# A change to a kernel

A Trainium2 kernel in raw Bass. Each change is traced through the code before it is run; then its result is given, and at the end why.

## The inputs

From the reference program:

~~~python
kernel_name = 'mk_xattn_ffn_d2_seqx_r8_b34d01'
~~~

The reference program's inputs, by name, type and shape:

~~~text
x: float32 [2, 512, 128]
ctx_1024: float32 [2, 77, 128]
L0_xattn_conv_w: float32 [4, 128, 128]
L0_xattn_conv_b: float32 [128]
L0_ffn_router_w: float32 [8, 128]
L0_ffn_router_b: float32 [8]
L0_ffn_W: float32 [8, 128, 256]
L0_ffn_V: float32 [8, 128, 256]
L0_ffn_W_out: float32 [8, 256, 128]
L1_xattn_Wq: float32 [128, 128]
L1_xattn_bq: float32 [128]
L1_xattn_Wk: float32 [128, 128]
L1_xattn_bk: float32 [128]
L1_xattn_Wv: float32 [128, 128]
L1_xattn_bv: float32 [128]
L1_xattn_Wo: float32 [128, 128]
L1_xattn_bo: float32 [128]
L1_ffn_router_w: float32 [160, 128]
L1_ffn_expert_bias: float32 [160]
L1_ffn_w_gate: float32 [160, 64, 128]
L1_ffn_w_down: float32 [160, 128, 64]
L1_ffn_w_gate_shared: float32 [64, 128]
L1_ffn_w_down_shared: float32 [128, 64]
~~~

## The kernel

This version passes the check below. Parts that the changes do not touch are left out, as marked.

~~~python
import concourse.bass as bass
from concourse import mybir
from contextlib import ExitStack
F32 = mybir.dt.float32
F32R = mybir.dt.float32r
BF16 = mybir.dt.bfloat16
ALU = mybir.AluOpType
ACT = mybir.ActivationFunctionType
AX = mybir.AxisListType
P = 128
B, T, C = 2, 512, 77
NT = B * T // P
HALF = 512
EPS = 1e-5
UNITS, RATE = 256, 4
NCONV = (C - RATE) // RATE + 1
CONV_ROWS = NCONV * RATE
E0, HID0, CAPACITY = 8, 256, 256
H, D = 16, 8
GROUPS, HG = 4, 4
STACK = 3 * HG * D
SCALE = D ** -0.5
E1, INTER, TOP, ROUTED_SCALE = 160, 64, 8, 2.5
UNITS0 = 2 * E0
# ... lines 25 to 29 left out
ROW_GROUPS, KT = 4, 4
# ... lines 31 to 52 left out
NSPLIT = _at
# ... lines 54 to 56 left out
RB0, BV, BO, EB = 0, E0, E0 + P, E0 + 2 * P
NROWS = E0 + 2 * P + E1
def build_program(nc, x, ctx, conv_w, conv_b, split_in, consts_in, rows_in, bqk_in, w0_in, sel0_in, w1_in, sel1_in, gate_dram,
                  out):
    stack = ExitStack()
    with stack:
        def sb(name, shape, dt=F32):
            return stack.enter_context(nc.sbuf_tensor(name, shape, dt))
        def sem(name):
            return stack.enter_context(nc.semaphore(name))
        resid = sb("resid", [P, NT, P])
# ... lines 68 to 79 left out
        par_hi = sb("par_hi", [P, NSPLIT], F32R)
# ... lines 81 to 83 left out
        rows = sb("rows", [P, NROWS])
# ... lines 85 to 100 left out
        NE = 8
        gate1 = sb("gate1", [P, 4, NT, E1])
        key1, prob1, rest1 = (gate1[:, i, :, :] for i in range(3))
        last1 = gate1[:, 3, :, :].rearrange("p n e -> p (n e)")
# ... lines 105 to 115 left out
        k3 = sb("k3", [STACK, GROUPS, B, C])
        k3_part = sb("k3_part", [STACK, GROUPS, B, C], F32R)
        stacks = sb("stacks", [P, GROUPS * NT * P + B * H * C], F32R)
        q_stack = stacks[:, 0:GROUPS * NT * P].rearrange("p (g t) -> p g t", g=GROUPS)
        k_stack = stacks[:, GROUPS * NT * P:GROUPS * NT * P + B * H * C].rearrange("p (b h c) -> p b h c", b=B, h=H)
# ... lines 121 to 129 stand in the diff
        prob_parts1 = turned[:, :].bitcast(BF16)[:, 0:3 * NT * BLOCK]\
            .rearrange("p (n g j e) -> p n g j e", n=NT, j=3, e=EC)
        spread = (turned[:, :], more_room[:, :], gate1[:, 2:4, :, :].rearrange("p a n e -> p (a n e)")[:, 0:4 * HALF])
        oT = sb("oT", [P, NT * P])
# ... lines 134 to 146 left out
        down_hi = chunks[2 * NUP:2 * NUP + NDOWN - 1] + [par_hi[:, NT * P:NT * P + HALF]]
# ... lines 148 to 153 left out
        waiting0 = [gated[:, :, :].rearrange(flat3), oT[:, :], silu_more[:, 0, :], silu_more[:, 1, :]]
# ... lines 155 to 158 left out
        h1_hi = [stacks[:, 2 * i * NT * P:(2 * i + 1) * NT * P] for i in range(NH1 - 1)] + [par_hi[:, 0:NT * P]]
        h1_lo = [stacks[:, (2 * i + 1) * NT * P:(2 * i + 2) * NT * P] for i in range(NH1 - 1)] + [par_lo[:, 0:NT * P]]
        shared_h = oT
        q_full = (gated[:, 0, :], gated[:, 1, :], hw[:, 0, :], hw[:, 1, :])
        yT = shifted[:, 0:NT, :].rearrange("p n d -> p (n d)")
        xT = yT
        psum = stack.enter_context(nc.psum_tensor("psum", [P, 8, HALF], F32))
        bank = [psum[:, i, :] for i in range(8)]
        acc = bank[6:8]
        def hi(name, a=0, b=None):
            s, e = SPLIT[name]
            return par_hi[:, s + a:(e if b is None else s + b)]
        def lo(name, a=0, b=None):
            s, e = SPLIT[name]
            return par_lo[:, s + a:(e if b is None else s + b)]
        def full(name):
            return par[:, slice(*SPLIT[name])]
# ... lines 176 to 182 stand in the diff
        conv_loaded = sem("conv_loaded")
        par_loaded = sem("par_loaded")
        par_late_loaded = sem("par_late_loaded")
# ... lines 186 to 191 left out
        dve_step = sem("dve_step")
        pool_step = sem("pool_step")
        var_ready = sem("var_ready")
        std_ready = sem("std_ready")
        xn_ready = sem("xn_ready")
        xT_psum = sem("xT_psum")
# ... lines 198 to 219 left out
        q_lo_ready = sem("q_lo_ready")
        q1_psum = sem("q1_psum")
        q1_hi_ready = sem("q1_hi_ready")
# ... lines 223 to 228 stand in the diff
        q_max_ready = [sem(f"q_max_ready{b}") for b in range(B)]
        scoresT_ready = sem("scoresT_ready")
        exp_done = sem("exp_done")
# ... lines 232 to 237 left out
        proj_done = sem("proj_done")
# ... lines 239 to 278 left out
        y_psum = sem("y_psum")
# ... lines 280 to 290 left out
        l0_silu = sem("l0_silu")
# ... lines 292 to 296 left out
        def unit0(u):
            if u < UNITS0 - 4:
                return divmod(u, 2)
            half, e = divmod(u - (UNITS0 - 4), 2)
            return E0 - 2 + e, half
        def by_part(a):
            return a.rearrange("p (i q) -> p i q", i=2)
# ... lines 304 to 314 stand in the diff
            return a[:, t0:t1, 0:BLOCK].rearrange("p n (g e) -> p n g e", e=EC)
        def period_gates(w):
            r, half, _ = pairs_of(w)
# ... lines 318 to 326 left out
        def pairs_of(w):
            r, i = divmod(w, PER1)
            half, first = divmod(i, 2)
            return r, half, 2 * first
        def load_shifted(eng, b):
# ... lines 332 to 336 left out
            for i, (dst, t, p0, p1, row) in enumerate(pieces):
                if i == 2:
                    eng.wait_ge(rows_zeroed, 2)
                eng.dma_start(dst[p0:p1, t, :], x[b, row:row + p1 - p0, :]).then_inc(shift_loaded, 16)
        block = stack.enter_context(nc.Block())
        @block.sync
        def _(sp):
# ... lines 344 to 347 left out
            sp.wait_ge(zeroed, 1)
            for b in range(B):
                sp.dma_start(addend[UNITS - NCONV - P:P, b * (NT // B) + 1, :],
                             conv_b.unsqueeze(0).broadcast_to([NCONV, P])).then_inc(add_loaded, 16)
                sp.dma_start(addend[T - C - 3 * P:P, b * (NT // B) + 3, :], ctx[b, :, :]).then_inc(add_loaded, 16)
# ... lines 353 to 365 left out
            def spread_gates(r, half):
# ... lines 367 to 375 left out
                for i in range(2):
                    src = rows_of[r % KT - 1, r // KT, i, :, half * HALF:(half + 1) * HALF]
                    sp.dma_start(spread[slot][i * INTER:(i + 1) * INTER, :].rearrange("p (g t) -> p g t", g=ROW_GROUPS),
                                 src.unsqueeze(0).broadcast_to([INTER, ROW_GROUPS, HALF])).then_inc(l1_spread[slot], 16)
# ... lines 380 to 393 left out
            for i, (t0, t1) in enumerate(((0, NT // 2), (NT // 2, NT // 2 + 2), (NT // 2 + 2, NT))):
                sp.wait_ge(out_ready, i + 1)
                sp.dma_start(out.rearrange("b t d -> (b t) d").rearrange("(n p) d -> p n d", p=P)[:, t0:t1, :],
                             resid[:, t0:t1, :]).then_inc(stored, 16)
            sp.wait_ge(stored, 48)
        @block.gpsimd
        def _(pool):
            steps = [0]
            def step(ins):
                steps[0] += 1
                ins.then_inc(pool_step, 1)
                pool.wait_ge(pool_step, steps[0])
            pool.memset(shifted[:, 0:NT, :].rearrange("p (n two) d -> p n two d", two=2)[:, :, 1, :], 0.0)\
                .then_inc(rows_zeroed, 1)
# ... lines 408 to 415 stand in the diff
                    .then_inc(par_lo_ready, 1)
            pool.wait_ge(par_loaded, 16)
            pool.wait_ge(par_hi_ready, 1)
            par_low(0, NEARLY)
            pool.wait_ge(const_loaded, 16)
            pool.tensor_copy(ident_bf[:, :], ident).then_inc(ident_cast, 1)
            pool.tensor_copy(tri_bf[:, :], const[:, TRI:TRI + E0 * E0]).then_inc(ident_cast, 1)
            def split_part(high, low, full, width, done, count):
                pool.tensor_tensor(high, full, const[:, ONES:ONES + 1].broadcast_to([P, width]), ALU.mult)\
                    .then_inc(done, 1)
                pool.wait_ge(done, count + 1)
                pool.tensor_tensor(low, full, high.bitcast(F32), ALU.subtract).then_inc(done, 1)
                pool.wait_ge(done, count + 2)
            def split0_up(r):
                up = slice(0, 2 * HID0)
                pool.wait_ge(l0_loaded[r % 2], 16 * (r // 2 + 1))
                wait(pool, l0_a, 2 * (r - 1))
                split_part(w_hi[r % 2][:, up], w_lo[r % 2][:, up], raw[r % 2][:, up], 2 * HID0, l0_up_split, 2 * r)
            def split0_down(r):
                down = slice(2 * HID0, 3 * HID0)
                wait(pool, l0_down, 2 * (r - 1))
                split_part(w_hi[r % 2][:, down], w_lo[r % 2][:, down], raw[r % 2][:, down], HID0, l0_down_split, 2 * r)
            def split1(r):
                pool.wait_ge(l1_loaded[r % 2], 16 * (r // 2 + 1))
                if r == 0:
                    pool.wait_ge(l0_down, UNITS0)
# ... lines 442 to 448 left out
            def low_weights1(r):
# ... lines 450 to 453 left out
                pool.tensor_tensor(down_lo[r % NDOWN], raw[r % 2][:, HALF:2 * HALF], down_hi[r % NDOWN].bitcast(F32),
                                   ALU.subtract).then_inc(l1_down_split, 2)
            def keys_low():
                low = slice(2 * HG * D, STACK)
                pool.wait_ge(k3_ready, 2 * GROUPS)
                pool.tensor_tensor(k3_part[low, :, :, :], k3[low, :, :, :], k3_part[low, :, :, :].bitcast(F32),
                                   ALU.subtract).then_inc(k3_parted, 1)
# ... lines 461 to 466 left out
            def queries1_low():
                mid = slice(HG * D, 2 * HG * D)
                for g in range(GROUPS):
                    pool.wait_ge(q1_hi_ready, g + 1)
                    pool.wait_ge(q1_full_ready, g + 1)
                    dst = q_stack[mid, g, T:2 * T]
                    pool.tensor_tensor(dst, q_full[g][mid, :], dst.bitcast(F32), ALU.subtract).then_inc(q1_lo_ready, 1)
            def rows_low():
                for half in range(2):
                    cols = slice(half * HALF, (half + 1) * HALF)
                    pool.wait_ge(xT_hi_ready, 4 + half + 1)
                    pool.tensor_tensor(xT_lo[:, cols], xT[:, cols], xT_hi[:, cols].bitcast(F32), ALU.subtract)\
                        .then_inc(xT_lo_ready, 1)
            def gate_rests():
                def rest(k):
                    t0, t1 = GATE_SETS[k]
                    pool.wait_ge(prob_hi_ready, k + 1)
                    pool.tensor_tensor(by_cell(rest1, t0, t1), by_cell(prob1, t0, t1), prob_parts1[:, t0:t1, :, 0, :],
                                       ALU.subtract).then_inc(rest_ready, 1)
                def low(k):
# ... lines 487 to 489 left out
                    pool.tensor_tensor(prob_parts1[:, t0:t1, :, 2, :], by_cell(rest1, t0, t1),
                                       prob_parts1[:, t0:t1, :, 1, :], ALU.subtract).then_inc(prob_low_ready, 1)
                last = len(GATE_SETS) - 1
                rest(0)
                for k in range(1, last + 1):
# ... lines 495 to 501 stand in the diff
            pool.wait_ge(chosen_ready, 1)
            split0_down(0)
            split0_down(1)
# ... lines 505 to 508 left out
            for r in range(2, E0):
                split0_up(r)
                split0_down(r)
# ... lines 512 to 518 stand in the diff
            for r in range(2, NUP):
                split1(r)
            rows_low()
# ... lines 522 to 525 left out
        def _(act):
            def ln_std(n, t0, t1):
                act.wait_ge(var_ready, n)
# ... lines 529 to 531 left out
            def high_half(n, half):
                act.wait_ge(xT_psum, 2 * (n - 1) + half + 1)
                act.activation(xT_hi[:, half * HALF:(half + 1) * HALF], bank[half], ACT.Copy).then_inc(xT_hi_ready, 1)
            def full_then_high(n, count):
                act.wait_ge(xT_psum, 2 * n - 1)
                act.activation(xT[:, 0:HALF], bank[0], ACT.Copy).then_inc(xT_ready[0], 1)
                for half in range(2):
                    act.wait_ge(xT_ready[half], count)
# ... lines 540 to 545 left out
            act.dma_start(rows[:, :], rows_in.broadcast_to([P, NROWS])).then_inc(rows_loaded, 16)
# ... lines 547 to 551 left out
            act.activation(par_hi[:, 0:NEARLY], par[:, 0:NEARLY], ACT.Copy).then_inc(par_hi_ready, 1)
# ... lines 553 to 559 left out
            act.activation(eb_hi[:, :], rows[0:1, EB:EB + E1], ACT.Copy).then_inc(eb_hi_ready, 1)
            act.wait_ge(par_late_loaded, 16)
            act.activation(par_hi[:, NEARLY:NSPLIT], par[:, NEARLY:NSPLIT], ACT.Copy).then_inc(par_hi_ready, 1)
            ln_std(2, 0, NT)
            full_then_high(1, 1)
            for g in range(GROUPS):
                act.wait_ge(k_psum, g // 2 * 2 + 2)
                for part, dst in ((slice(0, STACK), k3_part), (slice(2 * HG * D, STACK), k3)):
                    act.activation(dst[part, g, :, :], bank[2 + g // 2][part, (g % 2) * B * C:(g % 2 + 1) * B * C]
                                   .rearrange("p (b c) -> p b c", b=B),
                                   ACT.Identity, bias=bqk[part, GROUPS + g:GROUPS + g + 1]).then_inc(k3_ready, 1)
            act.preload_act_table(ACT.Silu)
            def silu0(u):
                act.wait_ge(l0_b, u + 1)
                wait(act, l0_gated, u - 1)
                act.activation(by_part(silu0_out[u % 2]), psum[:, 2:4, :], ACT.Silu).then_inc(l0_silu, 1)
            def high0(v):
                act.wait_ge(l0_hw, v + 1)
                wait(act, l0_down, v + 1 - NH0)
                act.activation(h0_hi[v % NH0], weighed0[v % 2], ACT.Copy).then_inc(l0_hi, 1)
            def stack_head(h):
                act.wait_ge(k3_parted, 1)
                act.activation(k_stack[0:STACK, :, h, :], k3_part[:, h // HG, :, :].bitcast(F32), ACT.Copy,
                               scale=const[0:STACK, HMASK + h % HG:HMASK + h % HG + 1]).then_inc(k_stack_ready, 1)
# ... lines 584 to 595 left out
            act.wait_ge(l0_down, UNITS0 - 2)
# ... lines 597 to 599 left out
            v = UNITS0 - 1
            for part in range(2):
                cols = slice(part * HALF, (part + 1) * HALF)
                act.wait_ge(l0_hw, v + part + 1)
                act.activation(h0_hi[v % NH0][:, cols], weighed0[v % 2][:, cols], ACT.Copy).then_inc(l0_hi, 1)
            high_half(2, 0)
            act.wait_ge(l0_down, UNITS0)
            act.activation(yT[:, HALF:2 * HALF], acc[1], ACT.Copy).then_inc(yT_ready[1], 1)
            for g in range(GROUPS):
                act.wait_ge(q_psum, g + 1)
                act.activation(q_stack[0:STACK, g, 0:T], bank[2 + g][0:STACK, :], ACT.Identity,
                               bias=bqk[:, g:g + 1]).then_inc(q_hi_ready, 1)
            def head_exp(i):
                act.wait_ge(scoresT_ready, i + 1)
                wait(act, pv_done, i // HG - 1)
                act.activation(exps[:, i % NE, :], bank[head_bank(i)][0:C, :], ACT.Exp, scale=SCALE).then_inc(exp_done, 1)
# ... lines 616 to 661 stand in the diff
            act.activation(oT[:, T:2 * T], bank[1], ACT.Copy).then_inc(oT_ready[1], 1)
            for half in range(2):
                ln_std_half(3, half)
# ... lines 665 to 742 left out
        def _(dve):
            steps = [0]
            def step(ins):
                steps[0] += 1
                ins.then_inc(dve_step, 1)
                dve.wait_ge(dve_step, steps[0])
# ... lines 749 to 763 left out
            def statistics_half(half):
                statistics(resid, range(half * NT // 2, (half + 1) * NT // 2)).then_inc(var_ready, 1)
# ... lines 766 to 768 left out
            def low_half(n, half):
                cols = slice(half * HALF, (half + 1) * HALF)
# ... lines 771 to 773 left out
            def conv_operand():
                dve.wait_ge(convT_psum, 1)
                dve.wait_ge(zeroed, 2)
                at = UNITS - NCONV - P
# ... lines 778 to 782 left out
            statistics(shifted, range(NT + B)).then_inc(var_ready, 1)
# ... lines 784 to 797 left out
            statistics(resid, with_conv).then_inc(var_ready, 1)
# ... lines 799 to 801 left out
            for half in range(2):
                cols = slice(half * HALF, (half + 1) * HALF)
# ... lines 804 to 812 left out
            def gate0(u, part=slice(0, 2)):
                n, cols = part.stop - part.start, slice(part.start * HALF, part.stop * HALF)
                dve.wait_ge(l0_silu, u + 1)
                dve.wait_ge(l0_a, u + 1)
                dve.tensor_tensor(waiting0[u % NWAIT0][:, cols].rearrange("p (i q) -> p i q", i=n),
                                  silu0_out[u % 2][:, cols].rearrange("p (i q) -> p i q", i=n), psum[:, part, :], ALU.mult)\
                    .then_inc(l0_gated, 1)
            def weigh0(v, part=slice(0, 2)):
                n, cols = part.stop - part.start, slice(part.start * HALF, part.stop * HALF)
                dve.wait_ge(l0_gated, v + part.stop if v == UNITS0 - 1 else v + 1)
                dve.wait_ge(l0_gates, v + 1)
                wait(dve, l0_hi, v - 1)
                wait(dve, l0_lo, v - 1)
                dve.tensor_tensor(weighed0[v % 2][:, cols].rearrange("p (i q) -> p i q", i=n),
                                  waiting0[v % NWAIT0][:, cols].rearrange("p (i q) -> p i q", i=n),
                                  bank[4 + v % 2].unsqueeze(1).broadcast_to([P, n, HALF]), ALU.mult).then_inc(l0_hw, 1)
            def low0(v, part=slice(0, 2)):
                cols = slice(part.start * HALF, part.stop * HALF)
                dve.wait_ge(l0_hi, v + part.start + 1)
                dve.tensor_tensor(h0_lo[v % NH0][:, cols], weighed0[v % 2][:, cols], h0_hi[v % NH0][:, cols].bitcast(F32),
                                  ALU.subtract).then_inc(l0_lo, 1)
            other = lg0_psum.unsqueeze(2).broadcast_to([P, NT, E0, E0])
            own = lg0[:, :, :].unsqueeze(3).broadcast_to([P, NT, E0, E0])
            dve.tensor_tensor(pair_gt[:, :, :, :], other, own, ALU.is_gt)
            step(dve.tensor_tensor(pair_eq[:, :, :, :], other, own, ALU.is_equal))
            flat = "p n a b -> p n (a b)"
            dve.wait_ge(ident_cast, 2)
            step(dve.tensor_tensor(pair_eq[:, :, :, :].rearrange(flat), pair_eq[:, :, :, :].rearrange(flat),
                                   tri_bf[:, :].unsqueeze(1).broadcast_to([P, NT, E0 * E0]), ALU.mult))
            step(dve.tensor_tensor(pair_gt[:, :, :, :], pair_gt[:, :, :, :], pair_eq[:, :, :, :], ALU.add))
            step(dve.tensor_reduce(rank0[:, :, :], pair_gt[:, :, :, :], AX.X, ALU.add))
            dve.tensor_scalar(chosen0[:, :, :], rank0[:, :, :], 2.0, None, ALU.is_lt).then_inc(chosen_ready, 1)
            dve.tensor_scalar(second0[:, :, :], rank0[:, :, :], 1.0, None, ALU.is_equal)
            dve.tensor_scalar(first0[:, :, :], rank0[:, :, :], 0.0, None, ALU.is_equal)
            step(dve.tensor_reduce(top0[:, 0, :], lg0[:, :, :], AX.X, ALU.max))
            step(dve.tensor_tensor(tmp0[:, :, :], lg0[:, :, :], second0[:, :, :], ALU.mult))
# ... lines 849 to 855 stand in the diff
                                  bank[4][0:C, b * P:(b + 1) * P].rearrange("p (h d) -> p h d", h=H),
                                  rows[0:C, BV:BV + P].rearrange("p (h d) -> p h d", h=H), ALU.add).then_inc(v_ready, 1)
            dve.wait_ge(tanh_ready, 1)
            dve.tensor_scalar(top0[:, 4, :], top0[:, 3, :], -0.5, 0.5, ALU.mult, ALU.add)
            step(dve.tensor_scalar(top0[:, 5, :], top0[:, 3, :], 0.5, 0.5, ALU.mult, ALU.add))
            dve.tensor_tensor(first0[:, :, :], first0[:, :, :],
                              top0[:, 4, :].unsqueeze(2).broadcast_to([P, NT, E0]), ALU.mult)
            step(dve.tensor_tensor(second0[:, :, :], second0[:, :, :],
                                   top0[:, 5, :].unsqueeze(2).broadcast_to([P, NT, E0]), ALU.mult))
            step(dve.tensor_tensor(comb0[:, :, :], first0[:, :, :], second0[:, :, :], ALU.add))
            gate0(0)
            dve.wait_ge(place_ready, 1)
            step(dve.scalar_tensor_tensor(comb0[:, :, :], bank[7][:, 0:NT * E0].rearrange("p (n e) -> p n e", n=NT),
                                          float(CAPACITY), comb0[:, :, :], ALU.is_lt, ALU.mult))
            rest = tmp0[:, :, :]
            step(dve.tensor_copy(parts0[:, :, 0, :], comb0[:, :, :]))
            step(dve.tensor_tensor(rest, comb0[:, :, :], parts0[:, :, 0, :], ALU.subtract))
            step(dve.tensor_copy(parts0[:, :, 1, :], rest))
            dve.tensor_tensor(parts0[:, :, 2, :], rest, parts0[:, :, 1, :], ALU.subtract).then_inc(parts0_ready, 1)
# ... lines 875 to 877 left out
            for u in range(2, UNITS0 - 1):
# ... lines 879 to 883 left out
            u = UNITS0 - 1
            parts = (slice(0, 1), slice(1, 2))
            weigh0(u - 1)
            for part in parts:
                gate0(u, part)
            low0(u - 1)
# ... lines 890 to 896 stand in the diff
                weigh0(u, part)
            normalise_half(2, 0)
            for part in parts:
                low0(u, part)
            low_half(2, 0)
            def query_low(g):
                mid = slice(HG * D, 2 * HG * D)
                dve.wait_ge(q_hi_ready, g + 1)
# ... lines 905 to 931 stand in the diff
                dve.wait_ge(pv_turned, n + 1)
                pv = bank[0].rearrange("p (t h d) -> p t h d", t=NT // B, h=HG)
                step(dve.reciprocal(inv[:, n % 2, :, :], pv[:, :, :, D]))
                dve.tensor_tensor(onat[:, t0:t0 + NT // B, g * HG * D:(g + 1) * HG * D].rearrange("p t (h d) -> p t h d", h=HG),
                                  pv[:, :, :, 0:D],
                                  inv[:, n % 2, :, :].unsqueeze(3).broadcast_to([P, NT // B, HG, D]), ALU.mult)\
                    .then_inc(onat_ready, 1)
            def copy_group(n):
# ... lines 940 to 990 stand in the diff
            dve.tensor_copy(xT[:, HALF:2 * HALF], bank[1]).then_inc(xT_ready[1], 1)
            def choose(k):
                t0, t1 = GATE_SETS[k]
# ... lines 994 to 1002 left out
                step(last)
                for t in range(t0, t1):
                    last = dve.match_replace(key1[:, t, :], best1[:, t, :], key1[:, t, :], -3e38)
                step(last)
                step(dve.tensor_scalar(mask1[:, t0:t1, :], key1[:, t0:t1, 0:BLOCK], -1e38, None, ALU.is_lt))
            def keep_chosen(k):
# ... lines 1009 to 1011 left out
                dve.tensor_tensor(parts1[:, t0:t1, :, 0:3 * EC].rearrange("p n c (j e) -> p (n c) j e", e=EC),
                                  prob_parts1[:, t0:t1, :, :, :].rearrange("p n g j e -> p (n g) j e"),
                                  mask1[:, t0:t1, :].rearrange("p n (g e) -> p (n g) e", e=EC).unsqueeze(2)
                                  .broadcast_to(shape), ALU.mult).then_inc(parts1_ready, 1)
# ... lines 1016 to 1029 left out
            def add_shared():
                dve.wait_ge(shared_down, 1)
                for half in range(2):
                    part = resid[:, half * NT // 2:(half + 1) * NT // 2, :]
# ... lines 1034 to 1073 left out
            def outputs(t0, t1, at):
                for t in range(t0, t1):
                    last = dve.scalar_tensor_tensor(resid[:, t, :], bank[at][:, (t % 4) * P:(t % 4 + 1) * P],
                                                    scale1[:, t:t + 1], resid[:, t, :], ALU.mult, ALU.add)
                last.then_inc(out_ready, 1)
            dve.wait_ge(shared_added, 1)
            dve.wait_ge(y_psum, 3)
            outputs(0, NT // 2, 0)
            dve.wait_ge(half_done, 2)
            for i in range(2):
                cols = slice(i * 2 * P, (i + 1) * 2 * P)
                dve.tensor_copy(yT[:, HALF:2 * HALF][:, cols], acc[1][:, cols]).then_inc(last_yT_ready, 1)
# ... lines 1086 to 1089 left out
        def _(pe):
            mm = nc.tensor.matmul
            def three(dst, w, rhs, start, stop):
                (wh, wl), (rh, rl) = w, rhs
# ... lines 1094 to 1102 stand in the diff
            def transpose_rows(before, t0=0, t1=NT):
                for t in range(t0, t1):
                    pe.wait_ge(xn_ready, before + t + 1)
                    last = nc.tensor.transpose(bank[t // 4][:, (t % 4) * P:(t % 4 + 1) * P], xn[:, t, :], ident)
                    if t % 4 == 3:
                        last.then_inc(xT_psum, 1)
            pe.wait_ge(const_loaded, 16)
            for b in range(B):
                pe.wait_ge(xn_ready, b + 1)
                last = nc.tensor.transpose(bank[0][:, b * P:(b + 1) * P], xn[:, NT + b, :], ident)
# ... lines 1113 to 1115 left out
            for b in range(B):
                for r in range(RATE):
                    last = mm(bank[1][:, b * P:(b + 1) * P], conv_x[:, b, r, :], conv_w_sb[:, r, :],
# ... lines 1119 to 1122 left out
            for g in range(GROUPS):
                c = (g * STACK, (g + 1) * STACK)
                three(bank[2 + g // 2][0:STACK, (g % 2) * B * C:(g % 2 + 1) * B * C],
                      (hi("wk", *c), lo("wk", *c)), (hi("ctxT"), lo("ctxT")), True, True).then_inc(k_psum, 1)
# ... lines 1127 to 1158 left out
            def b0(u):
# ... lines 1160 to 1162 left out
                wait(pe, l0_silu, u)
                ups0(u, HID0, 2, l0_b)
            def a0(u):
                pe.wait_ge(xT_lo_ready, 2)
                wait(pe, l0_gated, u)
                ups0(u, 0, 0, l0_a)
            def gates0(v):
# ... lines 1170 to 1174 left out
                wait(pe, l0_hw, v - 1)
                mm(bank[4 + v % 2], sel[e % 2][0:3 * E0, :], combT0[:, half * HALF:(half + 1) * HALF], start=True, stop=True)\
                    .then_inc(l0_gates, 1)
            def down0(v):
                e, half = unit0(v)
                pe.wait_ge(l0_down_split, 2 * e + 2)
                for part in range(2):
                    pe.wait_ge(l0_lo, v + 1 + (part if v == UNITS0 - 1 else 0))
# ... lines 1183 to 1188 left out
            def transpose_back(n, t0=0, t1=NT):
                for t in range(t0, t1):
                    pe.wait_ge(yT_ready[t // 4], n + 1)
                    last = nc.tensor.transpose(bank[t // 4][:, (t % 4) * P:(t % 4 + 1) * P], yT[:, t * P:(t + 1) * P],
                                               ident)
                    if t % 4 == 3:
                        last.then_inc(y_psum, 1)
            pe.wait_ge(k3_ready, 2 * GROUPS)
# ... lines 1197 to 1202 left out
            for u in range(2, UNITS0):
                for v in WEIGH0.get(u, (UNITS0 - 2, UNITS0 - 1)):
                    gates0(v)
                b0(u)
                a0(u)
                for v in WEIGH0.get(u - 1, ()):
                    down0(v)
# ... lines 1210 to 1219 stand in the diff
                c = (g * STACK, (g + 1) * STACK)
                pe.wait_ge(xT_lo_ready, 3)
                three(bank[2 + g][0:STACK, :], (hi("wq", *c), lo("wq", *c)), cols(0), True, True).then_inc(q_psum, 1)
            transpose_back(0, NT // 2, NT)
# ... lines 1224 to 1265 stand in the diff
                              exps[:, (n * HG + j) % NE, :], start=True, stop=True)
                last.then_inc(pv_done, 1)
            def turn_group(n):
                pe.wait_ge(pv_copied, n + 1)
                pe.wait_ge(q_max_ready[0], GROUPS)
                wait(pe, onat_ready, n)
                for t in range(NT // B):
                    last = nc.tensor.transpose(bank[0][:, t * P:(t + 1) * P], pv_sb[:, n % 2, t * P:(t + 1) * P], ident)
# ... lines 1274 to 1369 stand in the diff
                    pe.wait_ge(xT_ready[t // 4], 2)
                    last = mm(bank[logits_bank(k)][:, (t - t0) * E1:(t - t0 + 1) * E1], xT[:, t * P:(t + 1) * P], full("rw1"),
                              start=False, stop=t == t1 - 1)
                last.then_inc(logits1, 1)
            for half in range(2):
                mm(acc[half], full("wgs"), xT[:, half * HALF:(half + 1) * HALF], start=True, stop=True)\
# ... lines 1376 to 1400 left out
            def up1(h):
# ... lines 1402 to 1408 left out
                three(bank[i], (up_hi[r % NUP][:, c], up_lo[r % NUP][:, c]), cols(half), True, True).then_inc(l1_up, 1)
            def gates1(w):
                r, half, _ = pairs_of(w)
# ... lines 1412 to 1538 left out
~~~

## The check

Each version is built for the chip and then run in the instruction-level simulator with its race detector on. The run must end, and the outputs must be finite and agree with the reference within bounds. A version can fail by a data race, a semaphore race, a deadlock, NaN or inf, wrong values, a read of memory that it has not written, or a refusal by the build. The simulator fills memory that was never written with NaN and refuses most reads of bytes that still belong to an earlier tile. The race detector takes semaphore waits and drains, with what follows from them, as order. Queue order serves between TensorE's matmuls and transposes, except in the row-tile case below; on another engine it does not order a compute instruction's write after an earlier compute instruction's read, whatever the distance. It also counts as data races, when nothing orders them, two engines on one PSUM bank and 32-partition quadrant, reads included; two matmuls from different row tiles of one tiling mode into one bank and quadrant; and two Pool instructions in which different Q7 cores both read or both write the same 16 partitions, the cores being counted from each operand's start partition. A wait on an engine's compute instruction covers its earlier compute instructions. Most reads of SBUF or PSUM bytes last written under another tensor's name are refused, padding included.

## Change 1, to the kernel above

~~~diff
--- before.py
+++ after.py
@@ -121,9 +121,8 @@
         values_room = sb("values_room", [P, B * H * CELL])
         v_ones = values_room[0:C, :].rearrange("p (b h c) -> p b h c", b=B, h=H)
         nmax = sb("nmax", [P, NT, H])
+        nmax_pad = sb("nmax_pad", [P, 2, P])
         exps = gate1[0:C, :, :, :].rearrange("p a n e -> p (a n e)")[:, 0:NE * HALF].rearrange("p (i q) -> p i q", i=NE)
-        nmax_pad = gate1[:, :, :, :].rearrange("p a n e -> p (a n e)")[:, NE * HALF:NE * HALF + 2 * 4 * P]\
-            .rearrange("p (i t c) -> p i t c", i=2, t=NT // B)
         pv_sb = turned[:, 0:2 * HALF].rearrange("p (i q) -> p i q", i=2)
         inv = sb("inv", [P, 2, NT // B, HG])
         onat = turned[:, 2 * HALF:4 * HALF].rearrange("p (n d) -> p n d", d=P)
@@ -176,7 +175,6 @@
         ident = const[:, IDENT:IDENT + P]
         rows_zeroed = sem("rows_zeroed")
         zeroed = sem("zeroed")
-        pads_zeroed = sem("pads_zeroed")
         x_loaded = sem("x_loaded")
         shift_loaded = sem("shift_loaded")
         add_loaded = sem("add_loaded")
@@ -223,6 +221,8 @@
         q1_full_ready = sem("q1_full_ready")
         q1_lo_ready = sem("q1_lo_ready")
         scores_ready = sem("scores_ready")
+        halves_added = sem("halves_added")
+        bias_added = sem("bias_added")
         max_taken = sem("max_taken")
         nmax_ready = sem("nmax_ready")
         nmaxT_psum = sem("nmaxT_psum")
@@ -304,11 +304,15 @@
         def wait(eng, s, value):
             if value > 0:
                 eng.wait_ge(s, value)
-        STEPS, TILES = B * GROUPS, NT // B
         def head_bank(i):
             return (2, 3, 5)[i % 3]
         def values_bank(n):
-            return 4 if n < STEPS - 1 else 5
+            return 4 if n < B * GROUPS - 1 else 5
+        def scores_part(n):
+            if n < NT:
+                return n // 2, n % 2 * 2, 2, 2 + n % 2 * 2
+            t, g = divmod(n - NT, GROUPS)
+            return NT // B + t, g, 1, 6 + n % 2
         def logits_bank(k):
             return 2 + k
         def by_cell(a, t0, t1):
@@ -408,8 +412,9 @@
             pool.memset(shifted[:, NT:NT + B, :], 0.0).then_inc(rows_zeroed, 1)
             pool.memset(addend[:, :, :], 0.0).then_inc(zeroed, 1)
             pool.memset(conv_x[:, :, :, :], 0.0).then_inc(zeroed, 1)
+            pool.memset(nmax_pad[:, :, :], 0.0).then_inc(zeroed, 1)
             pool.memset(v_ones[:, :, :, :], 0.0).then_inc(zeroed, 1)
-            pool.wait_ge(zeroed, 3)
+            pool.wait_ge(zeroed, 4)
             pool.memset(v_ones[:, :, :, D:D + 1], 1.0).then_inc(zeroed, 1)
             def par_low(c0, c1):
                 pool.tensor_tensor(par_lo[:, c0:c1], par[:, c0:c1], par_hi[:, c0:c1].bitcast(F32), ALU.subtract)\
@@ -495,7 +500,6 @@
                     rest(k)
                     low(k - 1)
                 low(last)
-            pool.memset(nmax_pad[:, :, :, :], 0.0).then_inc(pads_zeroed, 1)
             split0_up(0)
             pool.wait_ge(xn_ready, 2 * NT + B)
             split0_up(1)
@@ -512,7 +516,11 @@
             bias_low()
             queries1_low()
             pool.wait_ge(q1_lo_ready, GROUPS)
-            pool.wait_ge(max_taken, B * GROUPS * (NT // B))
+            pool.wait_ge(halves_added, 2)
+            pool.tensor_tensor(resid[:, :, :], resid[:, :, :], rows[:, BO:BO + P].unsqueeze(1).broadcast_to([P, NT, P]),
+                               ALU.add).then_inc(bias_added, 1)
+            pool.wait_ge(bias_added, 1)
+            pool.wait_ge(max_taken, NT + NT // B * GROUPS)
             for r in range(2):
                 split1(r)
             pool.memset(parts1[:, :, :, :], 0.0).then_inc(parts1_zeroed, 1)
@@ -616,46 +624,38 @@
             def query1(g):
                 mid = slice(HG * D, 2 * HG * D)
                 act.wait_ge(q1_psum, g + 1)
-                act.activation(q_stack[0:STACK, g, T:2 * T], bank[1][0:STACK, :], ACT.Identity,
+                act.activation(q_stack[0:STACK, g, T:2 * T], bank[6 + g % 2][0:STACK, :], ACT.Identity,
                                bias=bqk[:, g:g + 1]).then_inc(q1_hi_ready, 1)
-                act.activation(q_full[g][mid, :], bank[1][mid, :], ACT.Identity,
+                act.activation(q_full[g][mid, :], bank[6 + g % 2][mid, :], ACT.Identity,
                                bias=bqk[mid, g:g + 1]).then_inc(q1_full_ready, 1)
             def maxima(g):
-                act.wait_ge(nmaxT_psum, g + 1)
+                act.wait_ge(nmaxT_psum, NT // B)
                 act.activation(q_stack[STACK:P, g, 0:T], bank[0][STACK:P, :], ACT.Copy).then_inc(q_max_ready[0], 1)
             def copy_group(n):
                 act.wait_ge(pv_done, n + 1)
                 wait(act, pv_turned, n - 1)
                 act.activation(pv_sb[:, n % 2, :], bank[values_bank(n)], ACT.Copy).then_inc(pv_copied, 1)
-            maxima(0)
             ln_std_half(2, 1)
             act.preload_act_table(ACT.Exp)
-            for i in range(0, 4):
+            high_half(2, 1)
+            for g in range(GROUPS):
+                query1(g)
+            maxima(0)
+            maxima(1)
+            head_exp(0)
+            maxima(2)
+            head_exp(1)
+            maxima(3)
+            for i in range(2, 7):
                 head_exp(i)
-            maxima(1)
-            high_half(2, 1)
-            for i in range(4, 7):
+            copy_group(0)
+            for i in range(7, 11):
                 head_exp(i)
-            query1(0)
-            head_exp(7)
-            copy_group(0)
-            maxima(2)
-            for i in range(8, 11):
+            copy_group(1)
+            for i in range(11, 14):
                 head_exp(i)
-            query1(1)
-            head_exp(11)
-            copy_group(1)
-            maxima(3)
-            for i in range(12, 15):
-                head_exp(i)
-            query1(2)
-            head_exp(15)
             copy_group(2)
-            query1(3)
-            for i in range(16, 21):
-                head_exp(i)
-            copy_group(3)
-            for i in range(21, B * H):
+            for i in range(14, B * H):
                 head_exp(i)
             act.preload_act_table(ACT.Sqrt)
             act.wait_ge(oT_psum, 2)
@@ -849,7 +849,7 @@
             step(dve.tensor_reduce(top0[:, 1, :], tmp0[:, :, :], AX.X, ALU.add))
             dve.tensor_tensor(top0[:, 2, :], top0[:, 1, :], top0[:, 0, :], ALU.subtract).then_inc(diff_ready, 1)
             dve.wait_ge(v_psum, 1)
-            dve.wait_ge(zeroed, 4)
+            dve.wait_ge(zeroed, 5)
             dve.wait_ge(rows_loaded, 32)
             for b in range(B):
                 dve.tensor_tensor(v_ones[:, b, :, 0:D],
@@ -890,7 +890,12 @@
             def add_half(half, at, ready, value):
                 part = resid[:, half * NT // 2:(half + 1) * NT // 2, :]
                 dve.wait_ge(ready, value)
-                step(dve.tensor_tensor(part, part, bank[at].rearrange("p (n d) -> p n d", d=P), ALU.add))
+                last = dve.tensor_tensor(part, part, bank[at].rearrange("p (n d) -> p n d", d=P), ALU.add)
+                if ready is y_psum:
+                    last.then_inc(halves_added, 1)
+                    dve.wait_ge(halves_added, value)
+                else:
+                    step(last)
             add_half(0, 0, y_psum, 1)
             statistics_half(0)
             for part in parts:
@@ -905,27 +910,23 @@
                 dst = q_stack[mid, g, 0:T]
                 dve.scalar_tensor_tensor(dst, bank[2 + g][mid, :], bqk[mid, g:g + 1], dst.bitcast(F32),
                                          ALU.add, ALU.subtract).then_inc(q_lo_ready, 1)
-            def take_max(k, t0, t1):
-                b, g = divmod(k, GROUPS)
-                for t in range(t0, t1):
-                    n = k * TILES + t
-                    dve.wait_ge(scores_ready, n + 1)
-                    dve.tensor_reduce(nmax[:, b * TILES + t, g * HG:(g + 1) * HG],
-                                      bank[6 + n % 2][:, 0:HG * C].rearrange("p (h c) -> p h c", h=HG),
-                                      AX.X, ALU.max, negate=True).then_inc(max_taken, 1)
-            def part_max(k):
-                b, g = divmod(k, GROUPS)
-                dve.wait_ge(max_taken, (k + 1) * TILES)
-                if k == 0:
-                    dve.wait_ge(pads_zeroed, 1)
-                wait(dve, nmaxT_psum, k - 1)
-                src = nmax[:, b * TILES:(b + 1) * TILES, g * HG:(g + 1) * HG]
-                dst, low = (nmax_pad[:, k % 2, :, STACK + i * H + g * HG:STACK + i * H + (g + 1) * HG] for i in range(2))
-                step(dve.tensor_copy(dst.bitcast(F32R), src))
-                dve.tensor_tensor(low.bitcast(F32R), src, dst, ALU.subtract).then_inc(nmax_ready, 1)
             def copy_max(g):
-                dve.wait_ge(nmaxT_psum, GROUPS + g + 1)
+                dve.wait_ge(nmaxT_psum, NT)
                 dve.tensor_copy(q_stack[STACK:P, g, T:2 * T], bank[1][STACK:P, :]).then_inc(q_max_ready[1], 1)
+            def take_max(n):
+                t, g, count, at = scores_part(n)
+                dve.wait_ge(scores_ready, n + 1)
+                dve.tensor_reduce(nmax[:, t, g * HG:(g + count) * HG].rearrange("p (k h) -> p k h", k=count),
+                                  psum[:, at:at + count, 0:HG * C].rearrange("p k (h c) -> p k h c", h=HG),
+                                  AX.X, ALU.max, negate=True).then_inc(max_taken, 1)
+                if g + count < GROUPS:
+                    return
+                dve.wait_ge(max_taken, n + 1)
+                wait(dve, nmaxT_psum, t - 1)
+                dst = nmax_pad[:, t % 2, STACK:STACK + H]
+                step(dve.tensor_copy(dst.bitcast(F32R), nmax[:, t, :]))
+                dve.tensor_tensor(nmax_pad[:, t % 2, STACK + H:P].bitcast(F32R), nmax[:, t, :], dst, ALU.subtract)\
+                    .then_inc(nmax_ready, 1)
             def normalise_group(n):
                 b, g = divmod(n, GROUPS)
                 t0 = b * (NT // B)
@@ -940,51 +941,48 @@
                 dve.wait_ge(pv_done, n + 1)
                 wait(dve, pv_turned, n - 1)
                 dve.tensor_copy(pv_sb[:, n % 2, :], bank[values_bank(n)]).then_inc(pv_copied, 1)
-            def whole_max(k):
-                take_max(k, 0, TILES)
-                part_max(k)
-            def max_and_copy(k):
-                take_max(k, 0, TILES // 2)
-                copy_max(k - 1 - GROUPS)
-                take_max(k, TILES // 2, TILES)
-                part_max(k)
             query_low(0)
             query_low(1)
             add_half(1, 1, y_psum, 2)
-            statistics_half(1)
-            whole_max(0)
             query_low(2)
             query_low(3)
-            whole_max(1)
+            statistics_half(1)
+            take_max(0)
+            take_max(1)
             normalise_half(2, 1)
+            take_max(2)
+            take_max(3)
             low_half(2, 1)
-            whole_max(2)
-            whole_max(3)
-            whole_max(4)
-            max_and_copy(5)
+            for n in range(4, NT):
+                take_max(n)
+            for n in range(NT, NT + 3 * GROUPS):
+                take_max(n)
             normalise_group(0)
-            max_and_copy(6)
+            for n in range(NT + 3 * GROUPS, NT + 4 * GROUPS):
+                take_max(n)
             normalise_group(1)
-            step(dve.tensor_tensor(resid[:, :, :], resid[:, :, :],
-                                   rows[:, BO:BO + P].unsqueeze(1).broadcast_to([P, NT, P]), ALU.add))
+            copy_max(0)
             normalise_group(2)
+            copy_max(1)
+            copy_max(2)
+            copy_group(3)
+            copy_max(3)
+            normalise_group(3)
             copy_group(4)
-            max_and_copy(7)
-            normalise_group(3)
-            copy_max(3)
-            copy_group(5)
-            normalise_group(4)
             dve.wait_ge(oT_psum, 1)
             dve.tensor_copy(oT[:, 0:T], bank[6]).then_inc(oT_ready[0], 1)
+            normalise_group(4)
+            copy_group(5)
+            dve.wait_ge(bias_added, 1)
+            add_half(0, 7, proj_done, 1)
+            normalise_group(5)
             copy_group(6)
-            normalise_group(5)
-            add_half(0, 7, proj_done, 1)
+            normalise_group(6)
             copy_group(7)
-            normalise_group(6)
             normalise_group(7)
             statistics_half(0)
             normalise_half(3, 0)
-            add_half(1, 0, proj_done, 2)
+            add_half(1, 6, proj_done, 2)
             statistics_half(1)
             normalise_half(3, 1)
             dve.wait_ge(xT_psum, 6)
@@ -1094,9 +1092,6 @@
                 mm(dst, wh, rh, start=start, stop=False)
                 mm(dst, wh, rl, start=False, stop=False)
                 return mm(dst, wl, rh, start=False, stop=stop)
-            def filler(at, count):
-                for _ in range(count):
-                    mm(bank[at], hi("wq", 0, P), par_hi[:, 0:HALF], start=True, stop=True)
             def cols(half):
                 c = slice(half * HALF, (half + 1) * HALF)
                 return xT_hi[:, c], xT_lo[:, c]
@@ -1210,10 +1205,6 @@
             pe.wait_ge(l0_gated, UNITS0 + 1)
             transpose_back(0, 0, NT // 2)
             down0(UNITS0 - 2)
-            pe.wait_ge(l0_silu, UNITS0)
-            filler(2, 4)
-            pe.wait_ge(var_ready, 3)
-            filler(2, 5)
             transpose_rows(2 * NT + B, 0, NT // 2)
             down0(UNITS0 - 1)
             for g in range(GROUPS):
@@ -1224,42 +1215,39 @@
             def queries1(g):
                 c = (g * STACK, (g + 1) * STACK)
                 pe.wait_ge(xT_lo_ready, 4)
-                wait(pe, q1_full_ready, g)
-                three(bank[1][0:STACK, :], (hi("wq", *c), lo("wq", *c)), cols(1), True, True).then_inc(q1_psum, 1)
-            def scores(k, t0, t1):
-                b, g = divmod(k, GROUPS)
-                if b == 0:
-                    pe.wait_ge(q_lo_ready, g + 1)
+                wait(pe, q1_full_ready, g - 1)
+                three(bank[6 + g % 2][0:STACK, :], (hi("wq", *c), lo("wq", *c)), cols(1), True, True).then_inc(q1_psum, 1)
+            def scores(n):
+                t, g0, count, at = scores_part(n)
+                b = t // (NT // B)
+                if n < NT:
+                    pe.wait_ge(q_lo_ready, g0 + count)
                 else:
-                    pe.wait_ge(q1_lo_ready, g + 1)
-                for t in range(t0, t1):
-                    n = k * TILES + t
-                    wait(pe, max_taken, n - 1)
-                    mm(bank[6 + n % 2][:, 0:HG * C], q_stack[0:STACK, g, (b * TILES + t) * P:(b * TILES + t + 1) * P],
-                       k_stack[0:STACK, b, g * HG:(g + 1) * HG, :].rearrange("p h c -> p (h c)"),
-                       start=True, stop=True).then_inc(scores_ready, 1)
-            def turn_max(k):
-                b, g = divmod(k, GROUPS)
-                pe.wait_ge(nmax_ready, k + 1)
-                wait(pe, q_max_ready[b], g)
-                if k == GROUPS:
-                    pe.wait_ge(q1_full_ready, GROUPS)
-                for t in range(TILES):
-                    last = nc.tensor.transpose(bank[b][:, t * P:(t + 1) * P], nmax_pad[:, k % 2, t, :], ident)
-                last.then_inc(nmaxT_psum, 1)
+                    pe.wait_ge(q1_lo_ready, GROUPS)
+                wait(pe, max_taken, n - 1)
+                for k in range(count):
+                    g = g0 + k
+                    last = mm(bank[at + k][:, 0:HG * C], q_stack[0:STACK, g, t * P:(t + 1) * P],
+                              k_stack[0:STACK, b, g * HG:(g + 1) * HG, :].rearrange("p h c -> p (h c)"),
+                              start=True, stop=True)
+                last.then_inc(scores_ready, 1)
+            def turn_max(t):
+                pe.wait_ge(nmax_ready, t + 1)
+                nc.tensor.transpose(bank[t // 4][:, (t % 4) * P:(t % 4 + 1) * P], nmax_pad[:, t % 2, :], ident)\
+                    .then_inc(nmaxT_psum, 1)
             def heads(i0, i1):
                 for i in range(i0, i1):
                     b, h = divmod(i, H)
                     pe.wait_ge(q_max_ready[b], h // HG + 1)
                     if i == 0:
-                        pe.wait_ge(q_lo_ready, GROUPS)
+                        pe.wait_ge(max_taken, NT)
                     wait(pe, exp_done, i - 2)
                     mm(bank[head_bank(i)][0:C, :], k_stack[:, b, h, :], q_stack[:, h // HG, b * T:(b + 1) * T],
                        start=True, stop=True).then_inc(scoresT_ready, 1)
             def values(n):
                 b, g = divmod(n, GROUPS)
                 pe.wait_ge(exp_done, HG * (n + 1))
-                if n < STEPS - 1:
+                if n < B * GROUPS - 1:
                     wait(pe, pv_copied, n)
                 for j in range(HG):
                     last = mm(bank[values_bank(n)][CELL * j:CELL * (j + 1), :], v_ones[:, b, g * HG + j, :],
@@ -1274,96 +1262,105 @@
                 last.then_inc(pv_turned, 1)
             def turn_output(b):
                 pe.wait_ge(onat_ready, (b + 1) * GROUPS)
-                if b == 0:
-                    pe.wait_ge(max_taken, STEPS * TILES)
-                else:
-                    pe.wait_ge(q_max_ready[1], GROUPS)
+                pe.wait_ge(max_taken, NT + NT // B * GROUPS)
+                pe.wait_ge(q_max_ready[1], GROUPS)
                 for t in range(NT // B):
                     last = nc.tensor.transpose(bank[(6, 1)[b]][:, t * P:(t + 1) * P], onat[:, b * (NT // B) + t, :], ident)
                 last.then_inc(oT_psum, 1)
             def project(b):
                 pe.wait_ge(oT_ready[b], 1)
-                if b == 0:
-                    pe.wait_ge(max_taken, STEPS * TILES)
                 for t in range(NT // B):
                     c = slice((b * (NT // B) + t) * P, (b * (NT // B) + t + 1) * P)
-                    last = mm(bank[(7, 0)[b]][:, t * P:(t + 1) * P], oT[:, c], full("wo"), start=True, stop=True)
+                    last = mm(bank[(7, 6)[b]][:, t * P:(t + 1) * P], oT[:, c], full("wo"), start=True, stop=True)
                 last.then_inc(proj_done, 1)
             pe.wait_ge(k_stack_ready, H)
             pe.wait_ge(k_rows_ready, B)
-            scores(0, 0, 4)
-            filler(0, 3)
-            scores(1, 0, 2)
-            filler(0, 3)
+            for n in range(3):
+                scores(n)
             turn_max(0)
-            scores(1, 2, 4)
-            heads(0, 4)
-            scores(2, 0, 2)
+            transpose_rows(2 * NT + B, NT // 2, NT)
+            for n in range(3, 6):
+                scores(n)
             turn_max(1)
-            transpose_rows(2 * NT + B, NT // 2, NT)
-            heads(4, 7)
-            scores(2, 2, 4)
             queries1(0)
+            queries1(1)
+            scores(6)
+            scores(7)
+            turn_max(2)
+            queries1(2)
+            queries1(3)
+            turn_max(3)
+            heads(0, 1)
+            scores(NT)
+            scores(NT + 1)
+            heads(1, 2)
+            scores(NT + 2)
+            heads(2, 3)
+            scores(NT + 3)
+            heads(3, 4)
+            scores(NT + 4)
+            scores(NT + 5)
+            heads(4, 5)
+            turn_max(4)
+            scores(NT + 6)
+            heads(5, 6)
+            scores(NT + 7)
+            scores(NT + 8)
+            heads(6, 7)
             values(0)
             heads(7, 8)
-            scores(3, 0, 2)
-            turn_max(2)
-            scores(3, 2, 4)
-            heads(8, 11)
-            queries1(1)
+            scores(NT + 9)
+            turn_max(5)
+            heads(8, 9)
+            scores(NT + 10)
+            heads(9, 10)
+            scores(NT + 11)
+            turn_group(0)
+            scores(NT + 12)
+            heads(10, 11)
+            scores(NT + 13)
             values(1)
             heads(11, 12)
-            scores(4, 0, 2)
-            turn_max(3)
-            scores(4, 2, 4)
-            heads(12, 15)
-            queries1(2)
+            turn_max(6)
+            scores(NT + 14)
+            heads(12, 13)
+            scores(NT + 15)
+            turn_group(1)
+            heads(13, 14)
             values(2)
+            heads(14, 15)
+            turn_max(7)
             heads(15, 16)
-            turn_group(0)
-            queries1(3)
-            scores(5, 0, 2)
-            turn_max(4)
-            scores(5, 2, 4)
-            heads(16, 19)
+            turn_group(2)
+            heads(16, 17)
             values(3)
-            heads(19, 20)
-            turn_group(1)
-            scores(6, 0, 2)
-            turn_max(5)
-            scores(6, 2, 4)
-            heads(20, 23)
-            turn_group(2)
+            heads(17, 21)
+            turn_group(3)
+            heads(21, 22)
             values(4)
+            heads(22, 23)
+            turn_output(0)
             heads(23, 24)
-            turn_group(3)
-            scores(7, 0, 2)
-            turn_max(6)
-            scores(7, 2, 4)
-            heads(24, 27)
+            turn_group(4)
+            heads(24, 25)
             values(5)
-            heads(27, 28)
-            turn_group(4)
-            turn_max(7)
-            turn_output(0)
-            heads(28, 31)
+            heads(25, 26)
+            project(0)
+            heads(26, 27)
+            turn_group(5)
+            heads(27, 30)
             values(6)
-            heads(31, 32)
-            turn_group(5)
-            project(0)
+            heads(30, 32)
+            turn_group(6)
             values(7)
-            turn_group(6)
             turn_group(7)
             turn_output(1)
             project(1)
-            filler(5, 4)
             pe.wait_ge(eb_lo_ready, 1)
             for k, (t0, t1) in enumerate(GATE_SETS):
                 for i, part in enumerate((eb_hi, eb_lo)):
                     mm(bank[logits_bank(k)][:, 0:(t1 - t0) * E1].rearrange("p (n e) -> p n e", e=E1), ones_row[:, :],
                        part[:, :].unsqueeze(1).broadcast_to([1, t1 - t0, E1]), start=i == 0, stop=False)
-            pe.wait_ge(var_ready, 6)
-            filler(5, 4)
             transpose_rows(3 * NT + B)
             for k, (t0, t1) in enumerate(GATE_SETS):
                 for t in range(t0, t1):
~~~

### Trace

1. Hunks in order.
 - `nmax_pad` becomes its own [P, 2, P] SBUF tensor instead of a piece of `gate1`.
 - `pads_zeroed` goes; `halves_added` and `bias_added` come.
 - `scores_part(n)` replaces the STEPS/TILES numbering.
 - Pool zeroes `nmax_pad` early, so `zeroed` ends at 5, and takes over the `BO` bias add on `resid`. Its `max_taken` wait becomes 24.
 - ACT: `query1` reads banks 6/7, `maxima` waits for `nmaxT_psum` 4, and the order changes.
 - DVE: the `zeroed` wait is 5; `add_half`, `take_max`, `copy_max` and the order change; the last add reads bank 6.
 - PE: fillers go; queries1, scores, turn_max, turn_output, project and the order change.

2. Is the pad initialised? Pool's `zeroed` increments are addend 1, conv_x 2, nmax_pad 3, v_ones 4, then `pool.wait_ge(zeroed, 4)` and the ones make 5. The printed waits for 1 and 2 still name addend and conv_x. DVE waits for 5 before its v_ones work, hence before any pad write. The memset covers all 2*128 columns under the new name; DVE then fills 96:112 and 112:128. PE reads after `nmax_ready`. This closes.

3. Space: growth is 1024 bytes per partition. The total cannot be formed because many allocations are left out. It stays a residual risk.

4. Counts. n=0 gives t 0, g 0, count 2, banks 2,3; n=1 gives g 2, banks 4,5; n=7 gives t 3, banks 4,5; n=8 gives t 4, g 0, bank 6; n=23 gives t 7, g 3, bank 7. The total of 24 equals `NT + NT // B * GROUPS`. The reduce input is [P, count, 4, 77] and the output [P, count, 4]; VectorE has one PSUM input, and several banks in one read are allowed by the Trainium skill's advanced details page.

5. Do first scores overwrite unread q banks? scores(0) waits `q_lo_ready` 2 (banks 2,3 read by query_low 0,1); scores(1) waits 4. query_low itself follows `q_hi_ready`, so ACT has read too. scores(2) on 2,3 waits `max_taken` 1. scores(3) waits 2, which frees 4,5. No conflict.

6. Pad slots: t=2 reuses slot 0 after `nmaxT_psum` 1, which is turn_max(0). t=7 waits 6, which is turn_max(5). The read of `nmax` waits `max_taken` n+1, and `step` lies between the copy and the subtract.

7. Bank 0: it held xT half 0. high_half(2,0) and low_half(2,0) both finish before `xT_lo_ready` 3, which the queries wait for. turn_max 0..3 fill four column blocks, ACT reads partitions 96:128 after 4, and turn_group waits `q_max_ready[0]` 4. Bank 1: turn_max(4) needs `nmax_ready` 5, later on DVE than low_half(2,1). turn_output(1) waits `q_max_ready[1]` 4. Do all heads in one transpose spoil a group? Rows are 96+h and 112+h, the same layout the old pad columns gave, and k_stack's rows choose the head; the writes of those rows are left out, but the old pad also carried other groups' leftovers.

8. Banks 6/7: queries1(0) and (1) follow the evacuation of `acc`, through `yT_ready` in transpose_back. queries1(2) waits `q1_full_ready` 1, queries1(3) waits 2; both ACT reads of a bank come before that increment. scores(8) waits `q1_lo_ready` 4, and Pool had waited for all four full copies. scores(10) waits `max_taken` 9. turn_output(0) on bank 6 and project(0) on 7 come after `max_taken` 24. project(1) writes 6 after project(0) had waited `oT_ready[0]`. The later `acc` matmuls follow transposes that need normalise_half(3,1), after add_half(1,6).

9. Heads: heads(0) waits `max_taken` 8, freeing 2,3,4,5. Head i waits `exp_done` i-2 for its bank of three. head_exp(8) waits `pv_done` 1 for slot 0. values(7) on bank 5 needs `exp_done` 32; head 29 was that bank's last. Closed.

10. Pool bias add: does it overwrite `resid` while DVE still reads it? `halves_added` 2 comes before statistics_half(1) and normalise_half(2,1), so alone it does not suffice. But Pool first waits `q1_lo_ready` 4, which needs q1 results from ACT, from PE, which waited `xT_lo_ready` 4, from low_half(2,1), behind both readers on DVE. A wait on DVE's instruction covers them. `rows` was awaited by DVE (`rows_loaded` 32) before `halves_added`. Core mapping: queries1_low starts at partition 32, the bias at 0, so different cores touch the same partitions; the waits on `q1_lo_ready` and `bias_added` separate both sides. DVE waits `bias_added` before add_half(0,7). All operands are SBUF F32.

11. Deadlock, early: DVE takes 0,1, then normalise_half(2,1), which ACT's ln_std_half feeds. PE turn_max(0), transposes, scores 3 to 5; scores(5) needs take 3. low_half(2,1) needs high_half(2,1), now straight after preload. queries1 0,1 follow; scores 6,7 need takes 4,5; turn_max(3) needs take 7. ACT runs query1 four times, then maxima. This moves.

12. Middle: scores(19) needs `max_taken` 18. take 19 needs turn_max(4), issued before scores(14). turn_group(0) needs copy_group(0), after head_exp(6); PE has issued heads to 9. take 20 follows normalise_group(0). turn_max(6) needs take 19, turn_max(7) take 23, which needs turn_max(5). turn_group(2) needs copy_group(2), after head_exp(13), issued, and normalise_group(1). head 16 needs copy_max(0), after `nmaxT_psum` 8: turn_max(7) precedes. head 20 needs copy_max(1), behind normalise_group(2), fed by turn_group(2), earlier. turn_group(3) needs DVE copy_group(3), `pv_done` 4, earlier.

13. End: DVE copy_group(4) needs values(4), ahead of turn_output(0). turn_group(5) needs copy_group(5), behind normalise_group(4), fed by turn_group(4). add_half(0,7) needs project(0), issued before turn_group(5). turn_group(7) needs normalise_group(6) and copy_group(7), with values(7) ahead. No cycle.

14. `pv_copied` is incremented by ACT for 0..2 and DVE from 3. DVE's fourth waits `pv_done` 4, and values(3) had waited `pv_copied` 3. Ordered.

15. Removed PE waits: `l0_silu` and `var_ready` belonged to the fillers. Bank 2 reuse by queries is still covered, because `l0_gated` UNITS0+1 implies the last silu. Logits banks: `exp_done` 32 and `pv_copied` 8 precede. Bank 0's last reader is covered by `onat_ready` 8.

16. Pool's 24 is reached by exactly the 24 takes. What split1 overwrites is partly in left-out lines.

17. No fault was found. The riskiest new access is Pool's in-place add on `resid`, closed by `pool.wait_ge(q1_lo_ready, GROUPS)` with the PE wait `xT_lo_ready` 4. Residual doubt is SBUF space and hidden aliases. The forecast is that it will pass.

Verdict before the run: it passes the check (chance of passing: 86 in 100).

### Result

The version passed the check. It also gave the right result on a Trainium2 chip.

## Why change 1 passed

A near version failed with a data race:

~~~text
PsumBankConflict: PSUM bank conflict (core 0): DVE READ(psum) and the earlier PE WRITE(psum) both use PSUM bank 0, partitions 0-31, and nothing orders them: the earlier instruction is PE instruction #566 and engine DVE is only synchronized with PE instructions through #556.
Prior Instruction I-3764 :  PE Matmult wait:S[xn_ready]>=30 out=[dt.float32@psum_set+384:[[4096, 128], [1, 128]]] in=[dt.float32@const_set:[[468, 128], [1, 128]], dt.float32@xn_set+384:[[1280, 128], [1, 128]]] start_tensor_calc=True stop_tensor_calc=True is_transpose=True tile_size=(128, 128) tile_position=(0, 0)  update:S[xT_psum]++1
[cut]
~~~

From that version to this one:

~~~diff
--- before.py
+++ after.py
@@ -983,5 +983,5 @@
             statistics_half(0)
             normalise_half(3, 0)
-            add_half(1, 0, proj_done, 2)
+            add_half(1, 6, proj_done, 2)
             statistics_half(1)
             normalise_half(3, 1)
@@ -1272,5 +1272,5 @@
                 for t in range(NT // B):
                     c = slice((b * (NT // B) + t) * P, (b * (NT // B) + t + 1) * P)
-                    last = mm(bank[(7, 0)[b]][:, t * P:(t + 1) * P], oT[:, c], full("wo"), start=True, stop=True)
+                    last = mm(bank[(7, 6)[b]][:, t * P:(t + 1) * P], oT[:, c], full("wo"), start=True, stop=True)
                 last.then_inc(proj_done, 1)
             pe.wait_ge(k_stack_ready, H)
~~~

The easiest place to break is the tail of the attention block. The change removes `pe.wait_ge(var_ready, 6)`, which stood before `transpose_rows(3 * NT + B)`. That call's first four transposes write bank 0 and wait only for `xn_ready` 27 to 30. `normalise_half(3, 0)` supplies those counts, and DVE issues it before the second projection add.

The near version still had project(1) write bank 0 and `add_half(1, 0, proj_done, 2)` read it. Its message names the transpose at `psum_set+384` with `S[xn_ready]>=30`, which is t = 3 in bank 0, against a DVE read. The message's DVE instruction is not named, but the repair moves only project(1)'s output and that add off bank 0, so the add is the only DVE read of the bank that it takes away. Before the change the removed wait ordered them, because the sixth `var_ready` increment is `statistics_half(1)`, issued after the add.

Here project(1) writes `bank[(7, 6)[b]]` and the add reads bank 6. Bank 0's last earlier reader is `normalise_group(7)`, covered by `pe.wait_ge(onat_ready, (b + 1) * GROUPS)` at 8. Bank 6 is next written by the `acc` matmuls, after transposes that wait for `normalise_half(3, 1)`, itself behind the add.

The rule is the Trainium skill's PSUM page: two engines on one bank and quadrant need ordering. The checker's message applies it.

The trace in hindsight. Steps 8 and 15 hold the reasons that decide it: step 8 clears bank 6 after `add_half(1,6)`, and step 15 clears bank 0 through `onat_ready` 8. Step 15 is false in "`l0_silu` and `var_ready` belonged to the fillers": the wait for `var_ready` 6 also kept the bank 0 transposes behind `add_half(1, 0, proj_done, 2)`, and the move to bank 6 is what makes its removal safe. Step 17 ranked the Pool add on `resid` as riskiest and missed this place. The result settles the doubt of step 3 on SBUF space, and the doubts left to unseen lines in step 7 (the rows of `k_stack`) and step 16 (what `split1` overwrites), for the runs made.

To carry over. When a change drops a semaphore wait beside filler matmuls, list every PSUM bank the next TensorE writes touch and find which remaining wait covers each bank's last reader on another engine.
